# A change to a kernel

A Trainium2 kernel in Tile for eight cores. Each change is traced through the code before it is run; then its result is given, and at the end why.

## The inputs

From the reference program:

~~~python
kernel_name = 'mk_seq_preln_d1_jaxref_r4_123956'
~~~

The reference program's inputs, by name, type and shape, before any split over the cores:

~~~text
L0_attn_hidden_states: bfloat16 [2, 2048, 256]
L0_attn_Wq: bfloat16 [256, 256]
L0_attn_bq: bfloat16 [256]
L0_attn_Wqa: bfloat16 [256, 16]
L0_attn_bqa: bfloat16 [16]
L0_attn_Wk: bfloat16 [256, 256]
L0_attn_bk: bfloat16 [256]
L0_attn_Wka: bfloat16 [256, 16]
L0_attn_bka: bfloat16 [16]
L0_attn_Wt: bfloat16 [256, 256]
L0_attn_bt: bfloat16 [256]
L0_ffn_norm_weight: bfloat16 [256]
L0_ffn_router_w: bfloat16 [8, 256]
L0_ffn_sw1: bfloat16 [256, 1024]
L0_ffn_sb1: bfloat16 [1024]
L0_ffn_sw2: bfloat16 [1024, 256]
L0_ffn_sb2: bfloat16 [256]
L0_ffn_ew1: bfloat16 [8, 256, 1024]
L0_ffn_eb1: bfloat16 [8, 1024]
L0_ffn_ew2: bfloat16 [8, 1024, 256]
L0_ffn_eb2: bfloat16 [8, 256]
~~~

## The kernel

This version passes the check below.

~~~python
from contextlib import ExitStack
from concourse import mybir
from concourse.replica_groups import get_cc_xor_peer_info
import concourse.bass as bass
bf = mybir.dt.bfloat16
f32 = mybir.dt.float32
i16 = mybir.dt.int16
i32 = mybir.dt.int32
u32 = mybir.dt.uint32
ALU = mybir.AluOpType
ACT = mybir.ActivationFunctionType
AX = mybir.AxisListType
ENG = mybir.EngineType
def input_shard_spec():
    return {"L0_attn_hidden_states": ("core_a", ("core_b", "hbm"), None)}
def kernel(tc, ins, outs):
    nc = tc.nc
    out = outs[0]
    G = [list(range(8))]
    V, S, P, T = nc.vector, nc.scalar, nc.gpsimd, nc.tensor
    pid = V.partition_id()
    b4 = V.snap((pid // 4) * 4, min_val=0, max_val=4)
    b4s = S.snap((S.partition_id() // 4) * 4, min_val=0, max_val=4)
    x_in = ins["L0_attn_hidden_states"]
    def after(late, early):
        tc.add_manual_dep(late.ins, early.ins.name,
                          mybir.DependencyInfo(mybir.DependencyClass.Sync, mybir.DependencyReason.DATA), reason="pace")
    with ExitStack() as es:
        cp = es.enter_context(tc.sbuf_pool(name="const", bufs=1))
        wp = es.enter_context(tc.sbuf_pool(name="wts", bufs=1))
        sp = es.enter_context(tc.sbuf_pool(name="work", bufs=1))
        pacc = es.enter_context(tc.psum_pool(name="pacc", bufs=1))
        pmm = es.enter_context(tc.psum_pool(name="pmm", bufs=1))
        psm = es.enter_context(tc.psum_pool(name="psm", bufs=1))
        es.enter_context(tc.manual_schedule(engines={ENG.PE, ENG.SP, ENG.DVE, ENG.Activation, ENG.Pool}))
        turn = {"mm": 0, "sm": 0, "g": 0, "xga": 0}
        def ring(pool, shape, dt, name, n):
            turn[name] += 1
            return pool.tile(shape, dt, name=name, tag=f"{name}{turn[name] % n}")
        def mm(shape, dt=f32):
            return ring(pmm, shape, dt, "mm", 4)
        def sm(shape, dt=f32):
            return ring(psm, shape, dt, "sm", 2)
        def wt(name, shape):
            return wp.tile(shape, bf, name=name)
        bj = cp.tile([128, 10], f32, name="bj")
        V.memset(bj[:], 0.0)
        V.tensor_copy(bj[:, 8:9], bj[:, bass.ds(b4, 1)])
        kd = "(k p) n -> p k n"
        xb = sp.tile([128, 4, 256], bf, name="xb")
        xsrc = x_in[0].rearrange("(p a) d -> p a d", a=4)
        Wq, Wk, Wt_ = wt("Wq", [128, 2, 256]), wt("Wk", [128, 2, 256]), wt("Wt", [128, 2, 256])
        Wqa, Wka = wt("Wqa", [128, 2, 16]), wt("Wka", [128, 2, 16])
        nc.sync.dma_start(out=xb[:, 0:2], in_=xsrc[:, 0:2])
        nc.scalar.dma_start(out=Wq[:], in_=ins["L0_attn_Wq"][:, :].rearrange(kd, p=128))
        nc.sync.dma_start(out=xb[:, 2:4], in_=xsrc[:, 2:4])
        nc.scalar.dma_start(out=Wqa[:], in_=ins["L0_attn_Wqa"][:, :].rearrange(kd, p=128))
        nc.sync.dma_start(out=Wk[:], in_=ins["L0_attn_Wk"][:, :].rearrange(kd, p=128))
        vecs = wt("vecs", [128, 4, 2])
        nc.sync.dma_start(out=Wka[:], in_=ins["L0_attn_Wka"][:, :].rearrange(kd, p=128))
        for i, n in enumerate(("L0_attn_bq", "L0_attn_bk", "L0_ffn_norm_weight", "L0_attn_bt")):
            nc.sync.dma_start(out=vecs[:, i], in_=ins[n][:].rearrange("(k p) -> p k", p=128))
        nc.sync.dma_start(out=Wt_[:], in_=ins["L0_attn_Wt"][:, :].rearrange(kd, p=128))
        rw, rows = wt("rw", [8, 256]), wt("rows", [128, 2, 256])
        P.memset(rows[:], 0.0)
        nc.sync.dma_start(out=rw[:], in_=ins["L0_ffn_router_w"][:, :])
        for i, n in enumerate(("L0_attn_bq", "L0_attn_bt")):
            nc.sync.dma_start(out=rows[i:i + 1, 0], in_=ins[n][:].unsqueeze(0))
        nc.sync.dma_start(out=rows[0:1, 1], in_=ins["L0_ffn_sb2"][:].unsqueeze(0))
        sb1, eb1, eb2 = wt("sb1", [128, 8]), wt("eb1", [128, 8, 8]), wt("eb2", [8, 256])
        sw1, sw2 = wt("sw1", [128, 2, 1024]), wt("sw2", [128, 8, 256])
        w2r = "(p m) n -> p m n"
        early = wp.tile([128, 4, 2048], bf, name="ew_early", tag="ew_early")
        ew1 = [early[:, 2 * e].rearrange("p (k n) -> p k n", k=2) for e in range(2)]
        ew2 = [early[:, 2 * e + 1].rearrange("p (m n) -> p m n", m=8) for e in range(2)]
        ew1 += [wt(f"ew1_{e}", [128, 2, 1024])[:] for e in range(2, 8)]
        ew2 += [wt(f"ew2_{e}", [128, 8, 256])[:] for e in range(2, 8)]
        def load_big(t, src, gate):
            after(nc.sync.dma_start(out=t, in_=src), gate)
        def load_expert(e, which, gate):
            if which == 1:
                load_big(ew1[e], ins["L0_ffn_ew1"][e].rearrange(kd, p=128), gate)
            else:
                load_big(ew2[e], ins["L0_ffn_ew2"][e].rearrange(w2r, m=8), gate)
        onesb = cp.tile([128, 128], bf, name="onesb")
        P.memset(onesb[:], 1.0)
        identb = cp.tile([128, 128], bf, name="identb")
        P.affine_select(out=identb[:], in_=onesb[:], compare_op=ALU.is_equal, fill=0.0, base=0,
                        pattern=[[-1, 128]], channel_multiplier=1)
        cneg = cp.tile([128, 256], bf, name="cneg")
        P.memset(cneg[:], -1.0 / 256.0)
        Cm = cp.tile([128, 2, 256], bf, name="Cm")
        P.affine_select(out=Cm[:], in_=cneg[:].unsqueeze(1).to_broadcast([128, 2, 256]), compare_op=ALU.not_equal,
                        fill=255.0 / 256.0, base=0, pattern=[[128, 2], [-1, 256]], channel_multiplier=1)
        expo = cp.tile([128, 4], f32, name="expo")
        P.memset(expo[:], -0.5)
        mone = cp.tile([128, 4], f32, name="mone")
        P.memset(mone[:], -1.0)
        onesf = cp.tile([128, 128], f32, name="onesf")
        P.memset(onesf[:], 1.0)
        warm = cp.tile([128, 1], f32, name="warm")
        S.activation(warm[:], onesb[:, 0:1], ACT.Exp)
        S.copy(bj[:, 9:10], bj[:, bass.ds(b4s, 1)])
        st = sp.tile([128, 4, 6], f32, name="st")
        mv = sp.tile([128, 4, 2], f32, name="mv")
        rs1 = sp.tile([128, 4], f32, name="rs1")
        xT = sp.tile([128, 2, 512], bf, name="xT")
        def tr_w(W):
            pt = mm([128, 2, 256], bf)
            for ki in range(2):
                for ko in range(2):
                    T.transpose(pt[:, ko, ki * 128:(ki + 1) * 128], W[:, ki, ko * 128:(ko + 1) * 128], identb[:])
            return pt
        def center(W, transposed):
            pt = mm([128, 2, 256])
            for j in range(2):
                for k in range(2):
                    if transposed:
                        T.matmul(pt[:, j], lhsT=W[:, k, j * 128:(j + 1) * 128], rhs=Cm[:, k], start=(k == 0), stop=(k == 1))
                    else:
                        T.matmul(pt[:, j], lhsT=Cm[:, k, j * 128:(j + 1) * 128], rhs=W[:, k], start=(k == 0), stop=(k == 1))
            return pt
        def wtile(name):
            return wp.tile([128, 2, 256], bf, name=name)
        def proj(Wc, a, pt):
            for k in range(2):
                T.matmul(pt[:], lhsT=xT[:, k, a * 128:(a + 1) * 128], rhs=Wc[:, k], start=(k == 0), stop=(k == 1))
        def stats(a):
            V.bn_stats(out=st[:, a], in_=xb[:, a])
            V.bn_aggr(out=mv[:, a], in_=st[:, a])
        def xT_half(h):
            pt = mm([128, 2, 256], bf)
            for a in range(2):
                for k in range(2):
                    T.transpose(pt[:, k, a * 128:(a + 1) * 128], xb[:, 2 * h + a, k * 128:(k + 1) * 128], identb[:])
            return pt
        def warm_pe(n):
            pt = mm([128, 128])
            for _ in range(n):
                T.matmul(pt[:], lhsT=onesb[:], rhs=onesb[:], start=True, stop=True)
        warm_pe(17)
        p0 = xT_half(0)
        S.copy(xT[:, :, 0:256], p0[:])
        pWqT = center(Wq, True)
        WqTc = wtile("WqTc")
        S.copy(WqTc[:], pWqT[:])
        p1 = xT_half(1)
        ve1 = sp.tile([128, 4], f32, name="ve1")
        def bn(a):
            V.bn_stats(out=st[:, a], in_=xb[:, a])
        def ag(a):
            V.bn_aggr(out=mv[:, a], in_=st[:, a])
        bn(0)
        bn(1)
        ag(0)
        bn(2)
        ag(1)
        bn(3)
        ag(2)
        ag(3)
        V.tensor_scalar(out=ve1[:], in0=mv[:, :, 1], scalar1=1e-5, scalar2=None, op0=ALU.add)
        P.tensor_tensor(out=rs1[:], in0=ve1[:], in1=expo[:], op=ALU.pow)
        V.tensor_copy(xT[:, :, 256:512], p1[:])
        hm0 = cp.tile([128, 2, 16], f32, name="hm0")
        hm = cp.tile([128, 2, 16], f32, name="hm")
        P.affine_select(out=hm0[:], in_=onesf[:, :32].rearrange("p (k h) -> p k h", k=2), compare_op=ALU.is_ge, fill=0.0, base=0,
                        pattern=[[128, 2], [-16, 16]], channel_multiplier=1)
        P.affine_select(out=hm[:], in_=hm0[:], compare_op=ALU.is_ge, fill=0.0, base=15,
                        pattern=[[-128, 2], [16, 16]], channel_multiplier=-1)
        warm_pe(3)
        pf = sm([128, 2, 16])
        for ki in range(2):
            for ko in range(2):
                T.matmul(pf[:, ki], lhsT=WqTc[:, ko, ki * 128:(ki + 1) * 128], rhs=Wqa[:, ko], start=(ko == 0), stop=(ko == 1))
        Wqq = sp.tile([128, 2, 16], bf, name="Wqq")
        V.tensor_scalar(out=Wqq[:], in0=pf[:], scalar1=0.25, scalar2=None, op0=ALU.mult)
        pWqc = center(Wq, False)
        Wqc = wtile("Wqc")
        S.copy(Wqc[:], pWqc[:])
        triu = cp.tile([128, 128], bf, name="triu")
        P.affine_select(out=triu[:], in_=onesb[:], compare_op=ALU.is_gt, fill=0.0, base=0,
                        pattern=[[1, 128]], channel_multiplier=-1)
        iot = cp.tile([128, 256], i16, name="iot")
        P.iota(iot[:], pattern=[[1, 256]], base=0, channel_multiplier=0)
        reset = cp.tile([128, 4, 8], f32, name="reset")
        P.memset(reset[:], 1.0)
        P.memset(reset[:, :, 0:1], 0.0)
        xt = [sp.tile([128, 2, 512], bf, name=f"xt{a}") for a in range(4)]
        for a in range(4):
            P.memset(xt[a][:, :, 256:512], 0.0)
        io8 = cp.tile([128, 8, 8], f32, name="io8")
        P.iota(io8[:], pattern=[[0, 8], [1, 8]], base=0, channel_multiplier=0, allow_small_or_imprecise_dtypes=True)
        def score_mm(LT, W):
            ps = sm([128, 4, 16])
            for a in range(4):
                for k in range(2):
                    T.matmul(ps[:, a], lhsT=LT[:, k, a * 128:(a + 1) * 128], rhs=W[:, k], start=(k == 0), stop=(k == 1))
            return ps
        def b4h(ap):
            return ap.unsqueeze(1).to_broadcast([128, 4, 16])
        def soft_max(ps, tag, fill1, fill2, fill3):
            sc = sp.tile([128, 4, 16], f32, name="sc" + tag)
            V.tensor_tensor(out=sc[:], in0=ps[:], in1=rs1[:].unsqueeze(2).to_broadcast([128, 4, 16]), op=ALU.mult)
            m16 = sp.tile([128, 16], bf, name="m16" + tag)
            V.tensor_reduce(out=m16[:], in_=sc[:].rearrange("p a h -> p h a"), axis=AX.X, op=ALU.max)
            pT = sm([16, 128], bf)
            T.transpose(pT[:], m16[:], identb[:])
            fill1()
            nm = sp.tile([16, 1], bf, name="nm" + tag)
            V.tensor_reduce(out=nm[:], in_=pT[:], axis=AX.X, op=ALU.max, negate=True)
            pa = sm([128, 2, 3, 16])
            T.matmul(pa[:, :, 2], lhsT=nm[:].to_broadcast([16, 128]), rhs=identb[:16, :16].unsqueeze(1).to_broadcast([16, 2, 16]), start=True, stop=True)
            fill2()
            d = sp.tile([128, 4, 16], f32, name="d" + tag)
            V.tensor_tensor(out=d[:], in0=sc[:], in1=b4h(pa[:, 0, 2]), op=ALU.add)
            E = sp.tile([128, 4, 16], bf, name="E" + tag)
            S.activation(E[:], d[:], ACT.Exp)
            fill3()
            return E, pa
        def pool_send(E, pa, tok, tag):
            for j in range(2):
                for a in range(4):
                    T.matmul(pa[:, j, 0], lhsT=tok[:, a, j * 128:(j + 1) * 128], rhs=E[:, a], start=(a == 0), stop=(a == 3))
            for a in range(4):
                T.matmul(pa[:, :, 1], lhsT=onesb[:], rhs=E[:, a].unsqueeze(1).to_broadcast([128, 2, 16]), start=(a == 0), stop=(a == 3))
            t = sp.tile([128, 2, 3, 16], f32, name="t" + tag)
            V.tensor_tensor(out=t[:], in0=pa[:], in1=hm[:].unsqueeze(2).to_broadcast([128, 2, 3, 16]), op=ALU.mult)
            pay = sp.tile([128, 6], f32, name="pay" + tag)
            V.tensor_reduce(out=pay[:], in_=t[:].rearrange("p k j h -> p (k j) h"), axis=AX.X, op=ALU.add)
            al = sp.tile([128, 8, 6], f32, name="al" + tag)
            with tc.collective(replica_groups=G, shared_outs=[al[:]], sems=1) as cc:
                (recv,) = cc.sems
                inc = cc.remote_dma_broadcast_einops(al[:], pay[:], remote_sem=recv, repeat="R p f -> S p R f")
                cc.wait_inc(recv, inc, acquire=[al[:]])
            return al
        def combine(al, tag, scale=None):
            my = al[:, bass.ds(b4, 4), :].rearrange("p r (k j) -> p r k j", k=2)
            my_s = al[:, bass.ds(b4s, 4), :].rearrange("p r (k j) -> p r k j", k=2)
            M = sp.tile([128, 2], f32, name="M" + tag)
            first = V.tensor_reduce(out=M[:], in_=my[:, :, :, 2].rearrange("p r k -> p k r"), axis=AX.X, op=ALU.min)
            F2 = sp.tile([128, 4, 2], f32, name="F2" + tag)
            for k in range(2):
                S.activation(F2[:, :, k], my_s[:, :, k, 2], ACT.Exp, scale=-1.0, bias=M[:, k:k + 1])
            W = sp.tile([128, 4, 2, 2], f32, name="W" + tag)
            V.tensor_tensor(out=W[:], in0=my[:, :, :, 0:2], in1=F2[:].unsqueeze(3).to_broadcast([128, 4, 2, 2]), op=ALU.mult)
            R = sp.tile([128, 2, 2], f32, name="R" + tag)
            V.tensor_reduce(out=R[:], in_=W[:].rearrange("p r k j -> p k j r"), axis=AX.X, op=ALU.add)
            pr = sp.tile([128, 2], f32, name="pr" + tag)
            ri = sp.tile([128, 2], f32, name="ri" + tag)
            V.reciprocal(ri[:], R[:, :, 1])
            num = R[:, :, 0]
            if scale is not None:
                u = sp.tile([128, 2], f32, name="u" + tag)
                V.tensor_tensor(out=u[:], in0=num, in1=scale[:], op=ALU.mult)
                num = u[:]
            pr = sp.tile([128, 2], f32, name="pr" + tag)
            V.tensor_tensor(out=pr[:], in0=num, in1=ri[:], op=ALU.mult)
            return pr, first
        Qt = sp.tile([128, 4, 256], bf, name="Qt")
        Kt = sp.tile([128, 4, 256], bf, name="Kt")
        Wkc = wtile("Wkc")
        def evac_tok(eng, dst, a, pt):
            if eng is S:
                S.activation(dst[:, a], pt[:], ACT.Copy, scale=rs1[:, a:a + 1])
            else:
                V.tensor_scalar(out=dst[:, a], in0=pt[:], scalar1=rs1[:, a:a + 1], scalar2=None, op0=ALU.mult)
        ps = score_mm(xT, Wqq)
        pWkc = center(Wk, False)
        S.copy(Wkc[:], pWkc[:])
        def tok_tile(Wc, dst, a, eng):
            pt = mm([128, 256])
            proj(Wc, a, pt)
            return lambda: evac_tok(eng, dst, a, pt)
        late = []
        def fq1():
            tok_tile(Wqc, Qt, 0, S)()
            tok_tile(Wqc, Qt, 1, S)()
        def fq2():
            late.append(tok_tile(Wqc, Qt, 2, V))
            late.append(tok_tile(Wqc, Qt, 3, S))
        def fq3():
            for f in late:
                f()
        Eq, paq = soft_max(ps, "q", fq1, fq2, fq3)
        alq = pool_send(Eq, paq, Qt, "q")
        vecf = cp.tile([128, 4, 2], f32, name="vecf")
        V.tensor_copy(vecf[:], vecs[:])
        bqb = sp.tile([128, 2, 128], bf, name="bqb")
        btb = sp.tile([128, 2, 128], bf, name="btb")
        for k in range(2):
            P.tensor_scalar(out=bqb[:, k], in0=onesb[:], scalar1=vecf[:, 0, k:k + 1], scalar2=None, op0=ALU.mult)
            P.tensor_scalar(out=btb[:, k], in0=onesb[:], scalar1=vecf[:, 3, k:k + 1], scalar2=None, op0=ALU.mult)
        Wka25 = sp.tile([128, 2, 16], f32, name="Wka25")
        V.tensor_scalar(out=Wka25[:], in0=Wka[:], scalar1=0.25, scalar2=None, op0=ALU.mult)
        Wkab = sp.tile([128, 2, 16], f32, name="Wkab")
        V.tensor_tensor(out=Wkab[:], in0=Wka25[:], in1=vecf[:, 0].unsqueeze(2).to_broadcast([128, 2, 16]), op=ALU.mult)
        kT = sp.tile([128, 2, 512], bf, name="kT")
        for j in range(2):
            pt = mm([128, 512])
            for k in range(2):
                T.matmul(pt[:], lhsT=Wkc[:, k, j * 128:(j + 1) * 128], rhs=xT[:, k], start=(k == 0), stop=(k == 1))
            S.copy(kT[:, j], pt[:])
        pr1, g1 = combine(alq, "q")
        after(nc.sync.dma_start(out=sb1[:], in_=ins["L0_ffn_sb1"][:].rearrange("(p m) -> p m", m=8)), g1)
        after(nc.sync.dma_start(out=eb2[:], in_=ins["L0_ffn_eb2"][:, :]), g1)
        load_big(sw1[:], ins["L0_ffn_sw1"][:, :].rearrange(kd, p=128), g1)
        load_big(sw2[:], ins["L0_ffn_sw2"][:, :].rearrange(w2r, m=8), g1)
        Wa = sp.tile([128, 2, 16], bf, name="Wa")
        for k in range(2):
            V.scalar_tensor_tensor(out=Wa[:, k], in0=Wka25[:, k], scalar=pr1[:, k:k + 1], in1=Wkab[:, k], op0=ALU.mult, op1=ALU.add)
        for a in range(4):
            tok_tile(Wkc, Kt, a, S)()
        qT = sp.tile([128, 2, 512], bf, name="qT")
        def q_transposed(k):
            pt = mm([128, 512], bf)
            for a in range(4):
                T.transpose(pt[:, a * 128:(a + 1) * 128], Qt[:, a, k * 128:(k + 1) * 128], identb[:])
            S.activation(qT[:, k], pt[:], ACT.Identity, bias=vecf[:, 0, k:k + 1])
        q_transposed(0)
        warm_pe(6)
        ps = score_mm(kT, Wa)
        pq = sp.tile([128, 2], f32, name="pq")
        V.tensor_tensor(out=pq[:], in0=pr1[:], in1=vecf[:, 0], op=ALU.add)
        bkq = sp.tile([128, 2], f32, name="bkq")
        x1p = [pacc.tile([128, 2, 256], f32, name=f"x1p{h}") for h in range(2)]
        def x1(a):
            return x1p[a % 2][:, a // 2]
        def acc_mm(a, lhsT, rhs, start=False, stop=False):
            T.matmul(x1(a), lhsT=lhsT, rhs=rhs, start=start, stop=stop, skip_group_check=True)
        q_transposed(1)
        warm_pe(4)
        def fk1():
            for a in (0, 1):
                acc_mm(a, identb[:], xb[:, a], start=(a < 2))
            warm_pe(2)
        def fk2():
            for a in (2, 3):
                acc_mm(a, identb[:], xb[:, a], start=(a < 2))
            acc_mm(0, identb[:], Qt[:, 0])
        def fk3():
            V.tensor_tensor(out=bkq[:], in0=pq[:], in1=vecf[:, 1], op=ALU.mult)
        Ek, pak = soft_max(ps, "k", fk1, fk2, fk3)
        alk = pool_send(Ek, pak, Kt, "k")
        sb1f = cp.tile([128, 8], f32, name="sb1f")
        P.tensor_copy(sb1f[:], sb1[:])
        eoS = []
        for i in range(2):
            t = sp.tile([128, 2, 512], bf, name=f"eoS{i}")
            P.memset(t[:], 0.0)
            eoS.append(t)
        WqT, WtT = wtile("WqT"), wtile("WtT")
        p = tr_w(Wt_)
        S.copy(WtT[:], p[:])
        prw = sm([128, 2, 8], bf)
        for k in range(2):
            T.transpose(prw[:, k], rw[:, k * 128:(k + 1) * 128], identb[:8, :8])
        Rf = sp.tile([128, 2, 8], f32, name="Rf")
        V.tensor_tensor(out=Rf[:], in0=prw[:], in1=vecf[:, 2].unsqueeze(2).to_broadcast([128, 2, 8]), op=ALU.mult)
        def split(dst, src):
            V.tensor_copy(dst[:, :, 0:8], src)
            V.tensor_tensor(out=dst[:, :, 8:16], in0=src, in1=dst[:, :, 0:8], op=ALU.subtract)
        RH = sp.tile([128, 2, 16], bf, name="RH")
        split(RH, Rf[:])
        for a in range(4):
            if a:
                acc_mm(a, identb[:], Qt[:, a])
            acc_mm(a, onesb[:], rows[:, 0])
        p = tr_w(Wq)
        def hl_mm(dst, l0, l1, W):
            for i, (k, o) in enumerate(((0, 0), (1, 0), (0, 8), (1, 8))):
                T.matmul(dst, lhsT=(l0, l1)[k], rhs=W[:, k, o:o + 8], start=(i == 0), stop=(i == 3))
        pwr = sm([128, 2, 8])
        for j in range(2):
            hl_mm(pwr[:, j], WtT[:, 0, j * 128:(j + 1) * 128], WtT[:, 1, j * 128:(j + 1) * 128], RH)
        def s48(name):
            return sp.tile([128, 4, 8], f32, name=name)
        def s4(name):
            return sp.tile([128, 4], f32, name=name)
        def bc(ap):
            return ap.unsqueeze(2).to_broadcast([128, 4, 8])
        def be(ap):
            return ap.unsqueeze(1).to_broadcast([128, 4, 8])
        pb = sm([128, 6, 8])
        for a in range(4):
            sl = slice(a * 128, (a + 1) * 128)
            hl_mm(pb[:, a], xT[:, 0, sl], xT[:, 1, sl], RH)
        hl_mm(pb[:, 4], onesb[:], onesb[:], RH)
        hl_mm(pb[:, 5], btb[:, 0], btb[:, 1], RH)
        warm_pe(10)
        pr2, g2 = combine(alk, "k", pq)
        S.copy(WqT[:], p[:])
        load_expert(0, 1, g2)
        after(nc.sync.dma_start(out=eb1[:], in_=ins["L0_ffn_eb1"][:, :].rearrange("e (p m) -> p e m", m=8)), g2)
        load_expert(0, 2, g2)
        for e in range(1, 8):
            load_expert(e, 1, g2)
            load_expert(e, 2, g2)
        WtR = sp.tile([128, 2, 8], f32, name="WtR")
        S.copy(WtR[:], pwr[:])
        pk = sp.tile([128, 2], f32, name="pk")
        V.tensor_tensor(out=pk[:], in0=pr2[:], in1=bkq[:], op=ALU.add)
        Wts = sp.tile([128, 2, 256], bf, name="Wts")
        for k in range(2):
            V.tensor_scalar(out=Wts[:, k], in0=Wt_[:, k], scalar1=pk[:, k:k + 1], scalar2=None, op0=ALU.mult)
        RHm = sp.tile([128, 2, 8], f32, name="RHm")
        for k in range(2):
            V.scalar_tensor_tensor(out=RHm[:, k], in0=WtR[:, k], scalar=pk[:, k:k + 1], in1=Rf[:, k], op0=ALU.mult, op1=ALU.add)
        RM = sp.tile([128, 2, 16], bf, name="RM")
        for a in (0, 2, 1, 3):
            for k in range(2):
                acc_mm(a, qT[:, k, a * 128:(a + 1) * 128], Wts[:, k], stop=(k == 1))
        warm_pe(11)
        st2 = sp.tile([128, 4, 6], f32, name="st2")
        mv2 = [sp.tile([128, 2, 2], f32, name=f"mv2{h}") for h in range(2)]
        ve2 = [sp.tile([128, 2], f32, name=f"ve2{h}") for h in range(2)]
        fr2 = [sp.tile([128, 2], f32, name=f"fr2{h}") for h in range(2)]
        nb2 = [sp.tile([128, 1], f32, name=f"nb2{h}") for h in range(2)]
        fr, mean = s4("fr"), s4("mean")
        hh = [sp.tile([128, 256], bf, name=f"hh{a}") for a in range(4)]
        nT = [sp.tile([128, 512], bf, name=f"nT{k}") for k in range(2)]
        def bn2(a):
            V.bn_stats(out=st2[:, a], in_=x1(a))
        def ag2(a):
            V.bn_aggr(out=mv2[a // 2][:, a % 2], in_=st2[:, a])
        def var_done(h):
            V.tensor_scalar(out=ve2[h][:], in0=mv2[h][:, :, 1], scalar1=1.0 + 1e-8, scalar2=1e-13, op0=ALU.mult, op1=ALU.add)
            P.tensor_tensor(out=fr2[h][:], in0=ve2[h][:], in1=expo[:, 0:2], op=ALU.pow)
        def hh_pair(h):
            V.scalar_tensor_tensor(out=nb2[h][:], in0=mv2[h][:, 1, 0:1], scalar=-1.0, in1=fr2[h][:, 1:2], op0=ALU.mult, op1=ALU.mult)
            S.activation(hh[2 * h + 1][:], x1(2 * h + 1), ACT.Identity, scale=fr2[h][:, 1:2], bias=nb2[h][:])
            V.tensor_scalar(out=hh[2 * h][:], in0=x1(2 * h), scalar1=mv2[h][:, 0, 0:1], scalar2=fr2[h][:, 0:1],
                            op0=ALU.subtract, op1=ALU.mult)
        def nT_half(h):
            pts = []
            for k in range(2):
                pt = mm([128, 256], bf)
                for a in range(2):
                    T.transpose(pt[:, a * 128:(a + 1) * 128], hh[2 * h + a][:, k * 128:(k + 1) * 128], identb[:])
                pts.append(pt)
            V.tensor_scalar(out=nT[0][:, h * 256:(h + 1) * 256], in0=pts[0][:], scalar1=vecf[:, 2, 0:1], scalar2=None, op0=ALU.mult)
            S.activation(nT[1][:, h * 256:(h + 1) * 256], pts[1][:], ACT.Copy, scale=vecf[:, 2, 1:2])
        bn2(0)
        bn2(2)
        ag2(0)
        bn2(1)
        V.tensor_copy(RM[:, :, 0:8], RHm[:])
        ag2(1)
        bn2(3)
        var_done(0)
        V.tensor_tensor(out=RM[:, :, 8:16], in0=RHm[:], in1=RM[:, :, 0:8], op=ALU.subtract)
        ag2(2)
        ag2(3)
        var_done(1)
        pg_ = sm([128, 3, 8])
        for j in range(2):
            hl_mm(pg_[:, j], WqT[:, 0, j * 128:(j + 1) * 128], WqT[:, 1, j * 128:(j + 1) * 128], RM)
        hl_mm(pg_[:, 2], bqb[:, 0], bqb[:, 1], RM)
        warm_pe(6)
        GM = sp.tile([128, 2, 16], bf, name="GM")
        csb = sp.tile([128, 2, 8], f32, name="csb")
        base, lm2 = s48("base"), s48("lm2")
        hh_pair(0)
        V.tensor_copy(GM[:, :, 0:8], pg_[:, 0:2])
        V.tensor_copy(csb[:], pb[:, 4:6])
        hh_pair(1)
        A_, B_ = s4("A_"), s4("B_")
        for h in range(2):
            P.tensor_copy(fr[:, 2 * h:2 * h + 2], fr2[h][:])
            P.tensor_copy(mean[:, 2 * h:2 * h + 2], mv2[h][:, :, 0])
        P.tensor_tensor(out=A_[:], in0=fr[:], in1=rs1[:], op=ALU.mult)
        P.tensor_tensor(out=B_[:], in0=A_[:], in1=mv[:, :, 0], op=ALU.mult)
        nT_half(0)
        V.tensor_tensor(out=GM[:, :, 8:16], in0=pg_[:, 0:2], in1=GM[:, :, 0:8], op=ALU.subtract)
        V.tensor_tensor(out=base[:], in0=pb[:, 0:4], in1=be(csb[:, 1]), op=ALU.add)
        nT_half(1)
        V.tensor_tensor(out=base[:], in0=base[:], in1=be(pg_[:, 2]), op=ALU.add)
        V.tensor_tensor(out=lm2[:], in0=be(csb[:, 0]), in1=bc(mean[:]), op=ALU.mult)
        pl = sm([128, 5, 8])
        hl_mm(pl[:, 4], onesb[:], onesb[:], GM)
        for a in range(4):
            sl = slice(a * 128, (a + 1) * 128)
            hl_mm(pl[:, a], xT[:, 0, sl], xT[:, 1, sl], GM)
        for a in range(4):
            acc_mm(a, onesb[:], rows[:, 1])
        lg, lgm, t1 = s48("lg"), s48("lgm"), s48("t1")
        V.tensor_tensor(out=lm2[:], in0=base[:], in1=lm2[:], op=ALU.subtract)
        V.tensor_tensor(out=t1[:], in0=pl[:, 0:4], in1=bc(A_[:]), op=ALU.mult)
        V.tensor_tensor(out=lm2[:], in0=lm2[:], in1=bc(fr[:]), op=ALU.mult)
        V.tensor_tensor(out=lgm[:], in0=be(pl[:, 4]), in1=bc(B_[:]), op=ALU.mult)
        V.tensor_tensor(out=t1[:], in0=t1[:], in1=lm2[:], op=ALU.add)
        V.tensor_tensor(out=lg[:], in0=t1[:], in1=lgm[:], op=ALU.subtract)
        gsh = sp.tile([128, 8, 512], bf, name="gsh")
        def shared1(m, eng):
            ph = mm([128, 512])
            for k in range(2):
                T.matmul(ph[:], lhsT=sw1[:, k, m::8], rhs=nT[k][:], start=(k == 0), stop=(k == 1))
            if eng is S:
                S.activation(gsh[:, m], ph[:], ACT.Relu, bias=sb1f[:, m:m + 1])
            else:
                V.tensor_scalar(out=gsh[:, m], in0=ph[:], scalar1=sb1f[:, m:m + 1], scalar2=0.0, op0=ALU.add, op1=ALU.max)
        def shared2(a):
            for m in range(8):
                acc_mm(a, gsh[:, m, a * 128:(a + 1) * 128], sw2[:, m])
        def shared_half(lo, hi):
            for m in range(lo, hi):
                acc_mm(3, gsh[:, m, 384:512], sw2[:, m])
        ex, pr = s48("ex"), s48("pr")
        S.activation(ex[:], lg[:], ACT.Exp, scale=-1.0)
        shared1(0, S)
        shared1(1, S)
        shared1(2, S)
        shared1(3, S)
        V.tensor_scalar(out=ex[:], in0=ex[:], scalar1=1.0, scalar2=None, op0=ALU.add)
        V.reciprocal(pr[:], ex[:])
        mx8 = s48("mx8")
        ix8 = sp.tile([128, 4, 8], u32, name="ix8")
        for a in range(4):
            V.max(out=mx8[:, a], in_=pr[:, a])
        for a in range(4):
            V.max_index(out=ix8[:, a], in_max=mx8[:, a], in_values=pr[:, a])
        oh = sp.tile([128, 4, 2, 8], f32, name="oh")
        V.tensor_tensor(out=oh[:], in0=io8[:].rearrange("p (a t) e -> p a t e", a=4),
                        in1=ix8[:, :, 0:2].unsqueeze(3).to_broadcast([128, 4, 2, 8]), op=ALU.is_equal)
        mask = sp.tile([128, 4, 8], bf, name="mask")
        V.tensor_tensor(out=mask[:], in0=oh[:, :, 0], in1=oh[:, :, 1], op=ALU.add)
        for m in range(4, 8):
            shared1(m, S)
        pe2 = sm([128, 2, 8], bf)
        for k in range(2):
            T.transpose(pe2[:, k], eb2[:, k * 128:(k + 1) * 128], identb[:8, :8])
        eb2T = sp.tile([128, 2, 8], f32, name="eb2T")
        prk = sm([128, 13, 8])
        T.matmul(prk[:, 0:4], lhsT=triu[:], rhs=mask[:], start=True, stop=True)
        T.matmul(prk[:, 4:8], lhsT=onesb[:], rhs=mask[:], start=True, stop=True)
        for j in range(4):
            T.matmul(prk[:, 9 + j:13], lhsT=onesb[:], rhs=mask[:, 0:4 - j], start=(j == 0), stop=(j == 3), skip_group_check=True)
        for a in range(2):
            shared2(a)
        ci = sp.tile([1, 8], i32, name="ci")
        oi = sp.tile([1, 8, 8], i32, name="oi")
        cnt, inc_, off, rank = s48("cnt"), s48("inc_"), s48("off"), s48("rank")
        gp = [s48(f"gp{i}") for i in range(2)]
        pos = [s4(f"pos{i}") for i in range(2)]
        V.tensor_copy(cnt[:], prk[:, 4:8])
        V.tensor_copy(oi[:, :, 2:8:2], prk[0:1, 9:12].rearrange("p a e -> p e a"))
        V.tensor_tensor_scan(out=inc_[:].rearrange("p a e -> p (a e)"), data0=reset[:].rearrange("p a e -> p (a e)"),
                             data1=cnt[:].rearrange("p a e -> p (a e)"), initial=0.0, op0=ALU.mult, op1=ALU.add)
        V.tensor_scalar(out=ci[:], in0=prk[0:1, 12], scalar1=1.0, scalar2=512.0, op0=ALU.max, op1=ALU.min)
        V.tensor_tensor(out=off[:], in0=inc_[:], in1=cnt[:], op=ALU.subtract)
        V.tensor_copy(oi[:, :, 1:7:2], off[0:1, 1:4].rearrange("p a e -> p e a"))
        V.tensor_tensor(out=rank[:], in0=prk[:, 0:4], in1=off[:], op=ALU.add)
        V.tensor_copy(oi[:, :, 0:1], off[0:1, 0:1].rearrange("p a e -> p e a"))
        for i in range(2):
            V.tensor_tensor(out=gp[i][:], in0=rank[:], in1=oh[:, :, i], op=ALU.mult)
        for i in range(2):
            V.tensor_reduce(out=pos[i][:], in_=gp[i][:], axis=AX.X, op=ALU.add)
        why = "counts are clamped to 1..512; offsets are prefix sums of a tile's 256 picks or an expert's 512"
        def loads(ap, engines, top):
            return nc.values_load_multi_w_load_instructions(ap, engines=engines, min_val=0, max_val=top,
                                                            skip_runtime_bounds_check_because=why)[1]
        sh = {}
        def shapes(nm, eng, n_e):
            sh[nm] = [eng.shape_register(e) for e in range(8)]
            for q in range(2):
                eng.move_shape(sh[nm][4 * q:4 * q + 4], [[(1, n_e[e])] for e in range(4 * q, 4 * q + 4)])
        def dyn(nm, e, ap):
            return ap.shape_from_register(sh[nm][e])
        n_e = loads(ci[0:1, :], [ENG.PE, ENG.Activation], 512)
        shapes("T", T, n_e)
        shapes("S", S, n_e)
        offs = {"V": {}, "P": {}}
        def offsets(nm, e):
            n = 5 if nm == "V" and e < 7 else 7
            offs[nm][e] = loads(oi[0:1, e, 0:n], [ENG.DVE if nm == "V" else ENG.Pool], 384)
        for e in range(2):
            offsets("P", e)
        pick = [[sp.tile([128, 256], bf, name=f"pick{a}{i}") for i in range(2)] for a in range(4)]
        for a in range(4):
            for i in range(2):
                V.tensor_scalar(out=pick[a][i][:], in0=iot[:], scalar1=pos[i][:, a:a + 1], scalar2=None, op0=ALU.is_equal)
        xga, gs, po = {}, {}, {}
        def seg_in(nm, e, a):
            return slice(0, 128) if a == 0 else bass.ds(offs[nm][e][2 * a], 128)
        def seg_tile(nm, e, a):
            return bass.ds(offs[nm][e][max(2 * a - 1, 0)], 128)
        def copy_in(nm, e, a):
            if a == 0:
                xga[e] = ring(sp, [128, 2, 512], bf, "xga", 3)
            (V if nm == "V" else P).tensor_copy(xga[e][:, :, seg_in(nm, e, a)], xt[a][:, :, seg_tile(nm, e, a)])
        for a in range(4):
            for k in range(2):
                pg = mm([128, 256])
                for i in range(2):
                    T.matmul(pg[:], lhsT=hh[a][:, k * 128:(k + 1) * 128], rhs=pick[a][i][:], start=(i == 0), stop=(i == 1))
                if k == 0 or a == 0:
                    S.activation(xt[a][:, k, 0:256], pg[:], ACT.Copy, scale=vecf[:, 2, k:k + 1])
                else:
                    V.tensor_scalar(out=xt[a][:, k, 0:256], in0=pg[:], scalar1=vecf[:, 2, k:k + 1], scalar2=None, op0=ALU.mult)
            copy_in("P", 0, a)
        shared2(2)
        eb1f = cp.tile([128, 8, 8], f32, name="eb1f")
        V.tensor_copy(eb1f[:], eb1[:])
        shapes("V", V, loads(ci[0:1, :], [ENG.DVE], 512))
        V.tensor_copy(eb2T[:], pe2[:])
        for a in range(4):
            copy_in("P", 1, a)
        den = s4("den")
        wgt = []
        Sm = [sp.tile([128, 2, 128], bf, name=f"Sm{a}") for a in range(4)]
        wsl = sp.tile([128, 4, 2], f32, name="wsl")
        def pick_weights():
            P.tensor_tensor(out=den[:], in0=mx8[:, :, 0], in1=mx8[:, :, 1], op=ALU.add)
            P.tensor_scalar(out=den[:], in0=den[:], scalar1=1e-6, scalar2=None, op0=ALU.add)
            P.tensor_tensor(out=den[:], in0=den[:], in1=mone[:], op=ALU.pow)
            for i in range(2):
                w_ = sp.tile([128, 4], bf, name=f"w{i}")
                P.tensor_tensor(out=w_[:], in0=mx8[:, :, i], in1=den[:], op=ALU.mult)
                wgt.append(w_)
        def slot_weights():
            pt = mm([128, 4, 2])
            for a in range(4):
                for j in range(2):
                    for i in range(2):
                        T.matmul(pt[:, a, j:j + 1], lhsT=pick[a][i][:, j * 128:(j + 1) * 128], rhs=wgt[i][:, a:a + 1], start=(i == 0), stop=(i == 1))
            V.tensor_copy(wsl[:], pt[:])
        def sm_block(a):
            pt = mm([128, 2, 128])
            for j in range(2):
                for i in range(2):
                    T.matmul(pt[:, j], lhsT=pick[a][i][:, j * 128:(j + 1) * 128], rhs=identb[:], start=(i == 0), stop=(i == 1))
            for j in range(2):
                S.activation(Sm[a][:, j], pt[:, j], ACT.Copy, scale=wsl[:, a, j:j + 1])
        eoT = [sp.tile([128, 2, 512], bf, name=f"eoT{a}") for a in range(4)]
        def copy_out(nm, e, a):
            (V if nm == "V" else P).tensor_copy(eoT[a][:, :, seg_tile(nm, e, a)], eoS[e % 2][:, :, seg_in(nm, e, a)])
        def up(e, m):
            if m == 0:
                gs[e] = ring(sp, [128, 8, 512], bf, "g", 2)
            ph = mm([128, 512])
            for k in range(2):
                T.matmul(dyn("T", e, ph[:]), lhsT=ew1[e][:, k, m::8], rhs=dyn("T", e, xga[e][:, k]), start=(k == 0), stop=(k == 1))
            if m % 2 == 0:
                S.activation(dyn("S", e, gs[e][:, m]), dyn("S", e, ph[:]), ACT.Relu, bias=eb1f[:, e, m:m + 1])
            else:
                V.tensor_scalar(out=dyn("V", e, gs[e][:, m]), in0=dyn("V", e, ph[:]), scalar1=eb1f[:, e, m:m + 1], scalar2=0.0, op0=ALU.add, op1=ALU.max)
        def down(e, m):
            if m == 0:
                po[e] = [sm([128, 512]) for k in range(2)]
            for k in range(2):
                T.matmul(dyn("T", e, po[e][k][:]), lhsT=ew2[e][:, m, k * 128:(k + 1) * 128], rhs=dyn("T", e, gs[e][:, m]), start=(m == 0), stop=(m == 7))
        def down_out(e):
            S.activation(dyn("S", e, eoS[e % 2][:, 0]), dyn("S", e, po[e][0][:]), ACT.Identity, bias=eb2T[:, 0, e:e + 1])
            V.tensor_scalar(out=dyn("V", e, eoS[e % 2][:, 1]), in0=dyn("V", e, po[e][1][:]), scalar1=eb2T[:, 1, e:e + 1], scalar2=None, op0=ALU.add)
        offsets("V", 2)
        for e in range(8):
            todo = iter(range(8))
            for m in range(8):
                up(e, m)
                if e == 0 and 2 <= m < 6:
                    shared_half(m - 2, m - 1)
                if e:
                    for _ in range((0, 0, 0, 2, 1, 1, 2, 2)[m]):
                        down(e - 1, next(todo))
                if m == 0 and e + 2 < 8:
                    offsets("P", e + 2)
                if m == 4 and 2 <= e <= 5:
                    sm_block(e - 2)
                if m % 2 and e + 2 < 8:
                    copy_in("VVVP"[m // 2], e + 2, m // 2)
                if m == 5 and e + 3 < 8:
                    offsets("V", e + 3)
            if e == 0:
                pick_weights()
            else:
                down_out(e - 1)
                for a in range(4):
                    copy_out("P", e - 1, a)
                if e == 1:
                    slot_weights()
        shared_half(4, 7)
        for m in range(8):
            down(7, m)
        down_out(7)
        for a in range(3):
            copy_out("V", 7, a)
        copy_out("P", 7, 3)
        shared_half(7, 8)
        of = out[:].flatten_outer_dims().rearrange("(r p a) d -> p r a d", r=8, p=128)
        order = (0, 1, 2, 3)
        obs, eo, pts = {}, {}, {}
        def back(a):
            pts[a] = [mm([128, 256], bf) for j in range(2)]
            eo[a] = sp.tile([128, 2, 256], bf, name=f"eo{a}")
            for j in range(2):
                for k in range(2):
                    T.transpose(pts[a][j][:, k * 128:(k + 1) * 128], eoT[a][:, k, j * 128:(j + 1) * 128], identb[:])
            V.tensor_copy(eo[a][:, 0], pts[a][0][:])
            S.copy(eo[a][:, 1], pts[a][1][:])
        def final(a):
            for j in range(2):
                acc_mm(a, Sm[a][:, j], eo[a][:, j], stop=(j == 1))
            obs[a] = sp.tile([128, 256], bf, name=f"ob{a}")
            (V.tensor_copy if a % 2 == 0 else S.copy)(obs[a][:], x1(a))
        back(0)
        back(1)
        for a in order:
            final(a)
            if a < 2:
                back(a + 2)
        ev = wp.tile([128, 4, 7, 256], bf, name="ev", tag="ew_early")
        with tc.collective(replica_groups=G, shared_outs=[ev[:]], sems=4) as cc:
            for arm in tc.SwitchCoreId([ENG.Pool, ENG.SP]):
                r = arm.logical % 8
                node, first = arm.node_id_4, arm.logical % 128 - r
                if r == 0:
                    n = sum(get_cc_xor_peer_info(first + q, q, node_id_4=node).peer_dma_mask.bit_count() for q in range(1, 8))
                    cc.wait_entry_barrier(synchronizes=[ev[:]])
                    for a in order:
                        nc.sync.dma_start(out=of[:, 0, a], in_=obs[a][:])
                    for a in order:
                        cc.wait_inc(cc.sems[a], n, acquire=[ev[:, a]])
                        nc.sync.dma_start(out=of[:, 1:8, a], in_=ev[:, a])
                else:
                    to = get_cc_xor_peer_info(first + r, r, node_id_4=node)
                    for a in order:
                        cc.remote_dma(ev[:, a, r - 1], obs[a][:], remote_sem=cc.sems[a], pid=to.peer_pid,
                                      routing_id=to.peer_routing_id, dma_engine_mask=to.peer_dma_mask)
~~~

## The check

Each version is built for the chip and then run in the instruction-level simulator with its race detector on. The run must end, and the outputs must be finite and agree with the reference within bounds. A version can fail by a data race, a semaphore race, a deadlock, NaN or inf, wrong values, a read of memory that it has not written, or a refusal by the build. The simulator fills memory that was never written with NaN and refuses most reads of bytes that still belong to an earlier tile. Tile gives a tile its slot at its first write; tiles of one tag take their slots in the order in which the code first writes them, while other ready work may be reordered; a deadlock over slots is found when the kernel is built. The race detector takes semaphore waits and drains, with what follows from them, as order. Queue order serves between TensorE's matmuls and transposes, except in the row-tile case below; on another engine it does not order a compute instruction's write after an earlier compute instruction's read, whatever the distance. It also counts as data races, when nothing orders them, two engines on one PSUM bank and 32-partition quadrant, reads included; two matmuls from different row tiles of one tiling mode into one bank and quadrant; and two Pool instructions in which different Q7 cores both read or both write the same 16 partitions, the cores being counted from each operand's start partition. A wait on an engine's compute instruction covers its earlier compute instructions. Most reads of SBUF or PSUM bytes last written under another tensor's name are refused, padding included.

## Change 1, to the kernel above

~~~diff
--- before.py
+++ after.py
@@ -61,15 +61,14 @@
         for i, n in enumerate(("L0_attn_bq", "L0_attn_bk", "L0_ffn_norm_weight", "L0_attn_bt")):
             nc.sync.dma_start(out=vecs[:, i], in_=ins[n][:].rearrange("(k p) -> p k", p=128))
         nc.sync.dma_start(out=Wt_[:], in_=ins["L0_attn_Wt"][:, :].rearrange(kd, p=128))
-        rw, rows = wt("rw", [8, 256]), wt("rows", [128, 2, 256])
+        rw, rows = wt("rw", [8, 256]), wt("rows", [128, 256])
         P.memset(rows[:], 0.0)
         nc.sync.dma_start(out=rw[:], in_=ins["L0_ffn_router_w"][:, :])
         for i, n in enumerate(("L0_attn_bq", "L0_attn_bt")):
-            nc.sync.dma_start(out=rows[i:i + 1, 0], in_=ins[n][:].unsqueeze(0))
-        nc.sync.dma_start(out=rows[0:1, 1], in_=ins["L0_ffn_sb2"][:].unsqueeze(0))
-        sb1, eb1, eb2 = wt("sb1", [128, 8]), wt("eb1", [128, 8, 8]), wt("eb2", [8, 256])
+            nc.sync.dma_start(out=rows[i:i + 1, :], in_=ins[n][:].unsqueeze(0))
+        sb1, eb1, eb2, sb2 = wt("sb1", [8, 128]), wt("eb1", [64, 128]), wt("eb2", [8, 256]), wt("sb2", [128, 256])
         sw1, sw2 = wt("sw1", [128, 2, 1024]), wt("sw2", [128, 8, 256])
-        w2r = "(p m) n -> p m n"
+        w2r = "(m p) n -> p m n"
         early = wp.tile([128, 4, 2048], bf, name="ew_early", tag="ew_early")
         ew1 = [early[:, 2 * e].rearrange("p (k n) -> p k n", k=2) for e in range(2)]
         ew2 = [early[:, 2 * e + 1].rearrange("p (m n) -> p m n", m=8) for e in range(2)]
@@ -301,7 +300,7 @@
                 T.matmul(pt[:], lhsT=Wkc[:, k, j * 128:(j + 1) * 128], rhs=xT[:, k], start=(k == 0), stop=(k == 1))
             S.copy(kT[:, j], pt[:])
         pr1, g1 = combine(alq, "q")
-        after(nc.sync.dma_start(out=sb1[:], in_=ins["L0_ffn_sb1"][:].rearrange("(p m) -> p m", m=8)), g1)
+        after(nc.sync.dma_start(out=sb1[:], in_=ins["L0_ffn_sb1"][:].rearrange("(m p) -> m p", m=8)), g1)
         after(nc.sync.dma_start(out=eb2[:], in_=ins["L0_ffn_eb2"][:, :]), g1)
         load_big(sw1[:], ins["L0_ffn_sw1"][:, :].rearrange(kd, p=128), g1)
         load_big(sw2[:], ins["L0_ffn_sw2"][:, :].rearrange(w2r, m=8), g1)
@@ -342,7 +341,6 @@
         Ek, pak = soft_max(ps, "k", fk1, fk2, fk3)
         alk = pool_send(Ek, pak, Kt, "k")
         sb1f = cp.tile([128, 8], f32, name="sb1f")
-        P.tensor_copy(sb1f[:], sb1[:])
         eoS = []
         for i in range(2):
             t = sp.tile([128, 2, 512], bf, name=f"eoS{i}")
@@ -351,20 +349,22 @@
         WqT, WtT = wtile("WqT"), wtile("WtT")
         p = tr_w(Wt_)
         S.copy(WtT[:], p[:])
-        prw = sm([128, 2, 8], bf)
+        prw = sm([128, 3, 8], bf)
         for k in range(2):
             T.transpose(prw[:, k], rw[:, k * 128:(k + 1) * 128], identb[:8, :8])
+        T.transpose(prw[:, 2], sb1[:], identb[:8, :8])
         Rf = sp.tile([128, 2, 8], f32, name="Rf")
-        V.tensor_tensor(out=Rf[:], in0=prw[:], in1=vecf[:, 2].unsqueeze(2).to_broadcast([128, 2, 8]), op=ALU.mult)
+        V.tensor_tensor(out=Rf[:], in0=prw[:, 0:2], in1=vecf[:, 2].unsqueeze(2).to_broadcast([128, 2, 8]), op=ALU.mult)
         def split(dst, src):
             V.tensor_copy(dst[:, :, 0:8], src)
             V.tensor_tensor(out=dst[:, :, 8:16], in0=src, in1=dst[:, :, 0:8], op=ALU.subtract)
         RH = sp.tile([128, 2, 16], bf, name="RH")
         split(RH, Rf[:])
+        S.copy(sb1f[:], prw[:, 2])
         for a in range(4):
             if a:
                 acc_mm(a, identb[:], Qt[:, a])
-            acc_mm(a, onesb[:], rows[:, 0])
+            acc_mm(a, onesb[:], rows[:])
         p = tr_w(Wq)
         def hl_mm(dst, l0, l1, W):
             for i, (k, o) in enumerate(((0, 0), (1, 0), (0, 8), (1, 8))):
@@ -390,7 +390,8 @@
         pr2, g2 = combine(alk, "k", pq)
         S.copy(WqT[:], p[:])
         load_expert(0, 1, g2)
-        after(nc.sync.dma_start(out=eb1[:], in_=ins["L0_ffn_eb1"][:, :].rearrange("e (p m) -> p e m", m=8)), g2)
+        after(nc.sync.dma_start(out=eb1[:], in_=ins["L0_ffn_eb1"][:, :].rearrange("e (m p) -> (e m) p", m=8)), g2)
+        after(nc.sync.dma_start(out=sb2[:], in_=ins["L0_ffn_sb2"][:].unsqueeze(0).to_broadcast([128, 256])), g2)
         load_expert(0, 2, g2)
         for e in range(1, 8):
             load_expert(e, 1, g2)
@@ -445,9 +446,9 @@
         bn2(1)
         V.tensor_copy(RM[:, :, 0:8], RHm[:])
         ag2(1)
+        V.tensor_tensor(out=RM[:, :, 8:16], in0=RHm[:], in1=RM[:, :, 0:8], op=ALU.subtract)
+        var_done(0)
         bn2(3)
-        var_done(0)
-        V.tensor_tensor(out=RM[:, :, 8:16], in0=RHm[:], in1=RM[:, :, 0:8], op=ALU.subtract)
         ag2(2)
         ag2(3)
         var_done(1)
@@ -480,8 +481,6 @@
         for a in range(4):
             sl = slice(a * 128, (a + 1) * 128)
             hl_mm(pl[:, a], xT[:, 0, sl], xT[:, 1, sl], GM)
-        for a in range(4):
-            acc_mm(a, onesb[:], rows[:, 1])
         lg, lgm, t1 = s48("lg"), s48("lgm"), s48("t1")
         V.tensor_tensor(out=lm2[:], in0=base[:], in1=lm2[:], op=ALU.subtract)
         V.tensor_tensor(out=t1[:], in0=pl[:, 0:4], in1=bc(A_[:]), op=ALU.mult)
@@ -493,17 +492,16 @@
         def shared1(m, eng):
             ph = mm([128, 512])
             for k in range(2):
-                T.matmul(ph[:], lhsT=sw1[:, k, m::8], rhs=nT[k][:], start=(k == 0), stop=(k == 1))
+                T.matmul(ph[:], lhsT=sw1[:, k, m * 128:(m + 1) * 128], rhs=nT[k][:], start=(k == 0), stop=(k == 1))
             if eng is S:
                 S.activation(gsh[:, m], ph[:], ACT.Relu, bias=sb1f[:, m:m + 1])
             else:
                 V.tensor_scalar(out=gsh[:, m], in0=ph[:], scalar1=sb1f[:, m:m + 1], scalar2=0.0, op0=ALU.add, op1=ALU.max)
         def shared2(a):
             for m in range(8):
-                acc_mm(a, gsh[:, m, a * 128:(a + 1) * 128], sw2[:, m])
-        def shared_half(lo, hi):
-            for m in range(lo, hi):
-                acc_mm(3, gsh[:, m, 384:512], sw2[:, m])
+                shared_mm(a, m)
+        def shared_mm(a, m):
+            acc_mm(a, gsh[:, m, a * 128:(a + 1) * 128], sw2[:, m])
         ex, pr = s48("ex"), s48("pr")
         S.activation(ex[:], lg[:], ACT.Exp, scale=-1.0)
         shared1(0, S)
@@ -523,19 +521,21 @@
                         in1=ix8[:, :, 0:2].unsqueeze(3).to_broadcast([128, 4, 2, 8]), op=ALU.is_equal)
         mask = sp.tile([128, 4, 8], bf, name="mask")
         V.tensor_tensor(out=mask[:], in0=oh[:, :, 0], in1=oh[:, :, 1], op=ALU.add)
-        for m in range(4, 8):
+        for m in range(4, 6):
             shared1(m, S)
-        pe2 = sm([128, 2, 8], bf)
-        for k in range(2):
-            T.transpose(pe2[:, k], eb2[:, k * 128:(k + 1) * 128], identb[:8, :8])
         eb2T = sp.tile([128, 2, 8], f32, name="eb2T")
         prk = sm([128, 13, 8])
         T.matmul(prk[:, 0:4], lhsT=triu[:], rhs=mask[:], start=True, stop=True)
         T.matmul(prk[:, 4:8], lhsT=onesb[:], rhs=mask[:], start=True, stop=True)
         for j in range(4):
             T.matmul(prk[:, 9 + j:13], lhsT=onesb[:], rhs=mask[:, 0:4 - j], start=(j == 0), stop=(j == 3), skip_group_check=True)
-        for a in range(2):
-            shared2(a)
+        for m in range(6, 8):
+            shared1(m, S)
+        pe2 = sm([128, 10, 8], bf)
+        for k in range(2):
+            T.transpose(pe2[:, k], eb2[:, k * 128:(k + 1) * 128], identb[:8, :8])
+        T.transpose(pe2[:, 2:10], eb1[:], identb[:64, :64])
+        shared2(0)
         ci = sp.tile([1, 8], i32, name="ci")
         oi = sp.tile([1, 8, 8], i32, name="oi")
         cnt, inc_, off, rank = s48("cnt"), s48("inc_"), s48("off"), s48("rank")
@@ -568,10 +568,11 @@
         n_e = loads(ci[0:1, :], [ENG.PE, ENG.Activation], 512)
         shapes("T", T, n_e)
         shapes("S", S, n_e)
-        offs = {"V": {}, "P": {}}
+        offs = {"V": {}, "P": {}, "S": {}}
+        eng_of = {"V": ENG.DVE, "P": ENG.Pool, "S": ENG.Activation}
         def offsets(nm, e):
             n = 5 if nm == "V" and e < 7 else 7
-            offs[nm][e] = loads(oi[0:1, e, 0:n], [ENG.DVE if nm == "V" else ENG.Pool], 384)
+            offs[nm][e] = loads(oi[0:1, e, 0:n], [eng_of[nm]], 384)
         for e in range(2):
             offsets("P", e)
         pick = [[sp.tile([128, 256], bf, name=f"pick{a}{i}") for i in range(2)] for a in range(4)]
@@ -597,11 +598,11 @@
                 else:
                     V.tensor_scalar(out=xt[a][:, k, 0:256], in0=pg[:], scalar1=vecf[:, 2, k:k + 1], scalar2=None, op0=ALU.mult)
             copy_in("P", 0, a)
-        shared2(2)
+        shared2(1)
         eb1f = cp.tile([128, 8, 8], f32, name="eb1f")
-        V.tensor_copy(eb1f[:], eb1[:])
+        V.tensor_copy(eb1f[:], pe2[:, 2:10])
         shapes("V", V, loads(ci[0:1, :], [ENG.DVE], 512))
-        V.tensor_copy(eb2T[:], pe2[:])
+        V.tensor_copy(eb2T[:], pe2[:, 0:2])
         for a in range(4):
             copy_in("P", 1, a)
         den = s4("den")
@@ -638,13 +639,13 @@
                 gs[e] = ring(sp, [128, 8, 512], bf, "g", 2)
             ph = mm([128, 512])
             for k in range(2):
-                T.matmul(dyn("T", e, ph[:]), lhsT=ew1[e][:, k, m::8], rhs=dyn("T", e, xga[e][:, k]), start=(k == 0), stop=(k == 1))
+                T.matmul(dyn("T", e, ph[:]), lhsT=ew1[e][:, k, m * 128:(m + 1) * 128], rhs=dyn("T", e, xga[e][:, k]), start=(k == 0), stop=(k == 1))
             if m % 2 == 0:
                 S.activation(dyn("S", e, gs[e][:, m]), dyn("S", e, ph[:]), ACT.Relu, bias=eb1f[:, e, m:m + 1])
             else:
                 V.tensor_scalar(out=dyn("V", e, gs[e][:, m]), in0=dyn("V", e, ph[:]), scalar1=eb1f[:, e, m:m + 1], scalar2=0.0, op0=ALU.add, op1=ALU.max)
         def down(e, m):
-            if m == 0:
+            if m == 0 and e < 7:
                 po[e] = [sm([128, 512]) for k in range(2)]
             for k in range(2):
                 T.matmul(dyn("T", e, po[e][k][:]), lhsT=ew2[e][:, m, k * 128:(k + 1) * 128], rhs=dyn("T", e, gs[e][:, m]), start=(m == 0), stop=(m == 7))
@@ -655,9 +656,14 @@
         for e in range(8):
             todo = iter(range(8))
             for m in range(8):
+                if e == 7 and m == 6:
+                    po[7] = [mm([128, 512]) for k in range(2)]
+                    for k in range(2):
+                        V.memset(po[7][k][:], 0.0)
                 up(e, m)
-                if e == 0 and 2 <= m < 6:
-                    shared_half(m - 2, m - 1)
+                if e == 0 and m:
+                    for q in range(m - 1, 8 if m == 7 else m):
+                        shared_mm(2, q)
                 if e:
                     for _ in range((0, 0, 0, 2, 1, 1, 2, 2)[m]):
                         down(e - 1, next(todo))
@@ -669,6 +675,8 @@
                     copy_in("VVVP"[m // 2], e + 2, m // 2)
                 if m == 5 and e + 3 < 8:
                     offsets("V", e + 3)
+                if m == 5 and e == 6:
+                    offsets("S", 7)
             if e == 0:
                 pick_weights()
             else:
@@ -677,17 +685,18 @@
                     copy_out("P", e - 1, a)
                 if e == 1:
                     slot_weights()
-        shared_half(4, 7)
+        for m in range(3):
+            shared_mm(3, m)
         for m in range(8):
             down(7, m)
-        down_out(7)
-        for a in range(3):
-            copy_out("V", 7, a)
-        copy_out("P", 7, 3)
-        shared_half(7, 8)
+        for m in range(3, 8):
+            shared_mm(3, m)
         of = out[:].flatten_outer_dims().rearrange("(r p a) d -> p r a d", r=8, p=128)
         order = (0, 1, 2, 3)
         obs, eo, pts = {}, {}, {}
+        def last_out(a):
+            S.activation(eoT[a][:, 0, seg_tile("S", 7, a)], po[7][0][:, seg_in("S", 7, a)], ACT.Identity, bias=eb2T[:, 0, 7:8])
+            V.tensor_scalar(out=eoT[a][:, 1, seg_tile("V", 7, a)], in0=po[7][1][:, seg_in("V", 7, a)], scalar1=eb2T[:, 1, 7:8], scalar2=None, op0=ALU.add)
         def back(a):
             pts[a] = [mm([128, 256], bf) for j in range(2)]
             eo[a] = sp.tile([128, 2, 256], bf, name=f"eo{a}")
@@ -700,8 +709,12 @@
             for j in range(2):
                 acc_mm(a, Sm[a][:, j], eo[a][:, j], stop=(j == 1))
             obs[a] = sp.tile([128, 256], bf, name=f"ob{a}")
-            (V.tensor_copy if a % 2 == 0 else S.copy)(obs[a][:], x1(a))
+            V.tensor_tensor(out=obs[a][:], in0=x1(a), in1=sb2[:], op=ALU.add)
+        last_out(0)
+        last_out(1)
         back(0)
+        last_out(2)
+        last_out(3)
         back(1)
         for a in order:
             final(a)
~~~

### Trace

1. The hunks, in order.
 - `rows` becomes [128,256]; the sb2 row leaves it. `sb1` becomes [8,128], `eb1` [64,128], `sb2` [128,256] is new, and `w2r` becomes `(m p)`.
 - The sb1 DMA becomes `(m p) -> m p`, and the Pool copy into `sb1f` goes.
 - `prw` grows to [128,3,8], with a transpose of `sb1`; `S.copy` fills `sb1f`.
 - The eb1 DMA becomes `(e m) p`; an sb2 broadcast DMA is added.
 - VectorE order changes around `var_done(0)`.
 - The four sb2 matmuls go. Slices of sw1 and ew1 become contiguous; `shared_mm` replaces `shared_half`.
 - `prk` precedes `pe2`, which is [128,10,8] with an eb1 transpose; shared2 work moves.
 - `offs["S"]` gives expert 7's offsets to ScalarE.
 - `po[7]` moves from tag `sm` to tag `mm`, allocated and zeroed at e=7, m=6.
 - `down_out(7)` and its copies become `last_out(a)`, reading `po[7]`, interleaved with `back`. `final` adds sb2 on VectorE.

2. Hidden-unit order. Before, unit h = p*8+m, matched by `m::8`. Now chunk m holds units m*128..m*128+127. `sw1[:, k, m * 128:(m + 1) * 128]` yields PSUM partition p = unit m*128+p, and `w2r` puts row m*128+p of sw2 at [p, m]. `sb1` row m transposed by an 8x8 identity gives `prw[:, 2]`, [p, m] = unit m*128+p. The three agree. For experts, row e*8+m of eb1 becomes column e*8+m of `pe2[:, 2:10]`, read as [p, e, m]. That agrees with `eb1f[:, e, m:m + 1]`.

3. Are the transposes legal? `pe2[:, 2:10]` starts at byte 32 and has 64 two-byte elements, contiguous. `prw[:, 2]` starts at byte 32 with 8. The Trainium skill says a 2-byte PE transpose writes aligned pairs; even counts on a 4-byte start land properly. `identb[:64, :64]` matches 64 input partitions.

4. Bias rows. `rows` row 0 receives bq and row 1 bt, the rest zero from `P.memset(rows[:], 0.0)`. The ones matmul sums them as before. sb2 now reaches the output through `V.tensor_tensor(out=obs[a][:], in0=x1(a), in1=sb2[:])`, with one PSUM input and one SBUF input, both starting at partition 0. All of `sb2` is written by its broadcast DMA; a DMA source may repeat. It was added after the layer-norm statistics before and still is.

5. VectorE order. `RM[:, :, 8:16]` needs `RM[:, :, 0:8]`, written above it. `var_done(0)` needs ag2(0) and ag2(1), both above. Values are unchanged.

6. The sm ring (2 tags). Call the `pwr` tag s0: `pb` s1, `pg_` s0, `pl` s1, `prk` s0, `pe2` s1, `po[0]` s0 and s1. `pg_` is last read in base, before `prk`; `pl` is last read in lg's inputs, before `pe2`. `prk` is last read in `rank`, and `pe2` is read into `eb1f` and `eb2T` before the expert loop. `down(0, 0)` first writes at e=1, m=3, after all of these. The ring order works.

7. Shared work counts. `shared2(0)` and `shared2(1)` give tiles 0 and 1 eight chunks each. At e=0, m=1..6 runs q=0..5, and m=7 runs `range(6, 8)`: eight for tile 2. Tile 3 gets range(3) plus range(3, 8): eight. Nothing is lost.

8. Expert 7's offsets. V loads 7 values at e=4, m=5, since `e < 7` is false. S loads 7 at e=6, m=5. `seg_tile` with a=3 needs index 5 and `seg_in` needs index 6, both present. The largest `seg_in` start is 384, and 384+128 = 512 fits `po[7]`.

9. Is `po[7]` read beyond its dynamic count? Columns past n_e hold zero from `V.memset(po[7][k][:], 0.0)`. VectorE writes leave the has_written bits alone, and `start=(m == 0)` makes the first matmul overwrite its columns. The read is of written, finite data.

10. The mm ring (4 tags), run by hand. Let the counter be c before e=7, m=6.
 - `po[7]` takes c+1 and c+2.
 - `up(7, 6)` takes c+3.
 - `up(7, 7)` takes c+4.
 - `down(7, m)` allocates nothing (`if m == 0 and e < 7`); `shared_mm` and `last_out` allocate nothing; `sm_block` is limited to e 2..5.
 - `back(0)` takes c+5 and c+6, which modulo 4 are the tags of `po[7][0]` and `po[7][1]`.

 Each tag has `bufs=1`. Is `po[7]` dead by then?

11. The emitted order is `last_out(0)`, `last_out(1)`, `back(0)`, `last_out(2)`, `last_out(3)`, `back(1)`. `last_out(2)` and `last_out(3)` read `po[7][0]` on ScalarE and `po[7][1]` on VectorE, after `back(0)`. So `pts[0][0]`'s first write, `T.transpose(pts[a][j]...)`, needs a slot whose release depends on ScalarE reads that come later in the code. `pts[0][1]` needs VectorE reads likewise.

12. Can the later reads go ahead? `back(0)` ends with `V.tensor_copy(eo[a][:, 0], pts[a][0][:])` and `S.copy(eo[a][:, 1], pts[a][1][:])`, standing on VectorE and ScalarE ahead of `last_out(2)`. The kernel opens `tc.manual_schedule(engines={ENG.PE, ENG.SP, ENG.DVE, ENG.Activation, ENG.Pool})`, which by its name fixes each engine's order as written. Then:
 - PE's transpose waits for `last_out(3)` on ScalarE.
 - ScalarE holds at its `S.copy`, which waits for PE's transposes.
 - VectorE holds at its `tensor_copy` in the same way.

 That is a cycle. If ready work could overtake on these engines, `last_out(2)` and `(3)` would run first and it would dissolve. The printed code does not show the body of `manual_schedule`.

13. Is strict order consistent with the older code? `p = tr_w(Wq)` is copied after only one further mm tile (`warm_pe(10)`). `late` evacuates tiles 2 and 3 before the next mm tile. In `soft_max`, `pa` takes `ps`'s slot, and `ps` has been read into `sc` earlier. Every older reuse has its last reader written ahead of the new first write. Only `po[7]` against `pts[0]` breaks that pattern.

14. Remaining places. `final` on VectorE for all four tiles shares banks x1p0 and x1p1 with later `acc_mm` calls; Tile orders two engines on one bank within a tensor. `last_out` has ScalarE and VectorE reading different banks. `ob` tiles feed the collective as before. SBUF growth is under 1 KiB.

15. Weighing. Layout, coverage and legality hold. The one fault is the slot cycle of steps 10 to 12: `back(0)` needs the two mm slots that `last_out(2)` and `last_out(3)` still read, while its own copies stand in front of them. With engine orders fixed this is certain and would be found during the build as a deadlock. The residual doubt is whether the scheduler may move `last_out` ahead. The forecast is a deadlock.

Verdict before the run: it deadlocks (chance of passing: 22 in 100).

### Result

The version deadlocked.

~~~text
concourse.bass_interp.DeadlockException: Deadlock detected!
Tile mm_1738 (needed by I-1741, InstMatmult from kernel.py::705) is waiting for a slot of tag 'mm3' of pool 'pmm' (bufs=1); all of that tag's slots are held by mm_1684.
If the tiles on a line above must be live at the same time, raise bufs= for their tag or give some of them another tag.
Core 0, ins I-1742, InstMatmult from kernel.py::705 deadlocked waiting for instruction I-1741, InstMatmult from kernel.py::705 to start in instruction I-1742
Core 0, ins I-1743, InstMatmult from kernel.py::705 deadlocked waiting for instruction I-1742, InstMatmult from kernel.py::705 to start in instruction I-1743
Core 0, ins I-1745, InstTensorCopy from kernel.py::706 deadlocked waiting for instruction I-1741, InstMatmult from kernel.py::705 to complete in instruction I-1745
Core 0, ins I-1745, InstTensorCopy from kernel.py::706 deadlocked waiting for instruction I-1742, InstMatmult from kernel.py::705 to complete in instruction I-1745
Core 0, ins I-1746, InstTensorCopy from kernel.py::707 deadlocked waiting for instruction I-1743, InstMatmult from kernel.py::705 to complete in instruction I-1746
Core 0, ins I-1746, InstTensorCopy from kernel.py::707 deadlocked waiting for instruction I-1744, InstMatmult from kernel.py::705 to complete in instruction I-1746
Core 0, ins I-1747, InstActivation from kernel.py::698 deadlocked waiting for instruction I-1746, InstTensorCopy from kernel.py::707 to start in instruction I-1747
Core 0, ins I-1748, InstTensorScalarPtr from kernel.py::699 deadlocked waiting for instruction I-1745, InstTensorCopy from kernel.py::706 to start in instruction I-1748
Core 0, ins I-1749, InstActivation from kernel.py::698 deadlocked waiting for instructi
~~~

## Trying a fix

Steps 10 to 12 found this fault. I-1741, the first transpose of `back(0)`, wants tag `mm3`, held by mm_1684, which fits `po[7][0]`; I-1745 and I-1746 are its two copies, and `last_out(2)` is I-1747 and I-1748. A repair must give `pts[0]` two tags already free.

~~~diff
--- before.py
+++ after.py
@@ -713,4 +713,5 @@
         last_out(0)
         last_out(1)
+        turn["mm"] += 2
         back(0)
         last_out(2)
~~~

`back(0)` now takes c+7 and c+8, the tags of `up(7, 6)` and `up(7, 7)`, both evacuated earlier. `back(1)` takes the two tags of `po[7]`, after all four `last_out` calls in the code; `back(2)` and `back(3)` follow copied tiles. No space is added. The remaining risk is a fault behind the deadlock, such as the 64-row transpose of `eb1` or the register-held reads of `po[7]`, neither of which has run yet. Chance of passing: 84 in 100.

The patched version passed the check.

The run confirms that the slot cycle was the fault the check met and that the hunks pass together, though no run tested them alone; the patched version was not run on a chip. The patch cures the fault and keeps the interleaving. `back(1)`'s transposes now need the reads of `last_out(2)` and `last_out(3)` finished; in the version that deadlocked, `back(0)`'s transposes, which stand ahead of them on TensorE, already needed those reads. A repair need not change the tags of `pts[0]`, as the text before the patch has it: by the code, writing those two calls before `back(0)` would also do.

## Why change 1 failed

The rule comes from the code: `pmm` has `bufs=1` and the ring has four tags, so a new tile's first write needs the old tile's last reader. Under the manual schedule, that reader must not stand behind an instruction that waits for the new tile.

In the kernel before, `po[7]` came from `sm`, and `down_out(7)` read it before any `back`.

On a chip. The build stops while the instructions are being ordered, so no program exists and nothing reaches a chip.

The trace in hindsight. Steps 10 to 12 hold and decided the case.

Step 12 rested on a guess about `manual_schedule` ("by its name fixes each engine's order as written"), whose body is not printed. The message bears it out for these lines, since the reads of `last_out(2)` wait for the copies of `back(0)` "to start". That also removes step 15's residual doubt that `last_out` might be moved ahead. The patched version bears out the rest of the trace's view: layout, coverage and legality passed the check.

To carry over. When a tile moves to another slot ring, or its readers move, under a manual schedule, count the ring forward to the next tile on each of its tags. Check that no reader of the old tile stands, on its own engine, behind an instruction that waits on the new one, directly or through another engine.
